# A change to a kernel

A Trainium2 kernel in raw Bass. Each change is traced through the code before it is run; then its result is given, and at the end why.

## The inputs

From the reference program:

~~~python
kernel_name = 'mk_hybrid_d1_jaxref_r8_0c09b9'
~~~

The reference program's inputs, by name, type and shape:

~~~text
L0_attn_a_x: float32 [8, 512, 128]
L0_attn_a_w_attn: float32 [384, 128]
L0_attn_a_w_proj: float32 [128, 128]
L0_attn_b_A_log: float32 [128, 16]
L0_attn_b_D: float32 [128]
L0_attn_b_dt_proj_w: float32 [128, 64]
L0_attn_b_dt_proj_b: float32 [128]
L0_attn_b_x_proj_w: float32 [64, 128]
L0_attn_b_B_proj_w: float32 [16, 128]
L0_attn_b_C_proj_w: float32 [16, 128]
L0_ffn_Wg: float32 [128, 8]
L0_ffn_W1: float32 [8, 128, 256]
L0_ffn_W2: float32 [8, 128, 256]
L0_ffn_W3: float32 [8, 256, 128]
~~~

## The kernel

This version passes the check below. Parts that the changes do not touch are left out, as marked.

~~~python
from contextlib import ExitStack
import numpy as np
import concourse.bass as bass
from concourse import mybir
ALU = mybir.AluOpType
ACT = mybir.ActivationFunctionType
AX_X = mybir.AxisListType.X
F32 = mybir.dt.float32
F16 = mybir.dt.float16
BF16 = mybir.dt.bfloat16
U32 = mybir.dt.uint32
I32 = mybir.dt.int32
P = 128
BATCH, T, C = 8, 512, 128
TILES = T // P
NT = BATCH * TILES
H, D = 16, 8
WINDOW = 64
QB = WINDOW
HG = 4
ROWS = 32
E, HID = 8, 256
HC = HID // P
NS = 16
DG = P // NS
G = C // DG
QUARTER, QUARTERS = 32, C // 32
SUBS = G // QUARTERS
RANK = 64
EPS = 1e-5
DT_MIN, DT_MAX = 0.001, 0.1
UP = 1024.0
W_UP = {"w1": 16.0, "w2": 8.0, "w3": 16.0}
Y_UP = W_UP["w2"] * W_UP["w3"]
E_MAX = 0.1052
LOG_POLY = np.polynomial.chebyshev.Chebyshev.interpolate(
    lambda e: np.log1p(e) / e, 5, domain=[1e-9, E_MAX]).convert(kind=np.polynomial.Polynomial).coef
RSQRT_LINKS = 12
MOMENT_LINKS = 1 + RSQRT_LINKS
STAT_LINKS = 2 * MOMENT_LINKS
def rsqrt(dve, chained, v, y, t, first):
    chained(dve.tensor_scalar(v, v, EPS, None, ALU.add), first + 1)
    chained(dve.tensor_scalar(t.bitcast(I32), v.bitcast(I32), 1, None, ALU.logical_shift_right), first + 2)
    dve.tensor_scalar(y.bitcast(I32), t.bitcast(I32), -1.0, float(0x5F3759DF), ALU.mult, ALU.add)
    chained(dve.tensor_scalar(v, v, -0.5, None, ALU.mult), first + 3)
    for k in range(3):
        chained(dve.tensor_tensor(t, y, y, ALU.mult), first + 4 + 3 * k)
        chained(dve.tensor_tensor(t, t, v, ALU.mult), first + 5 + 3 * k)
        chained(dve.scalar_tensor_tensor(y, t, 1.5, y, ALU.add, ALU.mult), first + 6 + 3 * k)
def moments(dve, chained, st, mv, rstd, tmp, t0, end, link):
    for t in range(t0, min(end, NT)):
        ins = dve.bn_aggr(mv[:, t, :], st[:, t, :])
    chained(ins, link + 1)
    rsqrt(dve, chained, mv[:, t0:end, 1], rstd[:, t0:end, 0], tmp[:, t0:end], link + 1)
def attention(nc, sb, psum, sem, X, K, W, loaded, x_loaded, st_out):
    assert E == BATCH
    PAD = QB
    PART = NT // 4
    AHEAD = TILES
    st = sb("a_st", [P, NT, 6], F32)
    mv = sb("a_mv", [P, NT + AHEAD, 2], F32)
# ... lines 62 to 66 left out
    rot_cos = sb("a_rot_cos", [P, 2 * C], F32)
    rot_sin = sb("a_rot_sin", [P, 2 * C], F32)
    rot = sb("a_rot", [P, 2 * C], F32)
    qs = sb("a_qs", [P, TILES, H * ROWS], F16)
    ks = sb("a_ks", [P, TILES, H * ROWS], F16)
# ... lines 72 to 79 left out
    yT = sb("a_yT", [P, C], F32)
    psS = [psum(f"a_psS{r}", [P, 512], F32) for r in range(HG)]
    psA = psum("a_psA", [P, 512], F32)
    psD = psum("a_psD", [P, 2 * HG, P], F16)
    psT = psum("a_psT", [P, 512], F32)
    psY = psum("a_psY", [P, 512], F32)
    made = sem("a_made")
    stats_ready = sem("a_stats_ready")
    start = sem("a_start")
    xn_ready = sem("a_xn_ready")
    xT_up = sem("a_xT_up")
    xT_ready = sem("a_xT_ready")
    qkv_up = sem("a_qkv_up")
    v_ready = sem("a_v_ready")
    rope_ready = sem("a_rope_ready")
    rot_ready = sem("a_rot_ready")
    hi_ready = sem("a_hi_ready")
# ... lines 97 to 116 left out
    w_low = sem("a_w_low")
    dve_step = sem("a_dve_step")
    HEADS = 24
    def per_head(stack, slot):
        return stack[:, slot, :].rearrange("p (h r) -> p h r", r=ROWS)
    with nc.Block() as block:
        @block.gpsimd
        def _(pool):
            pool.memset(xnT[:, 0:PAD], 0.0).then_inc(start, 1)
            pool.memset(qkT[:, :, 0:PAD], 0.0).then_inc(start, 1)
            pool.memset(v_sb[:], 0.0).then_inc(start, 1)
            pool.memset(qs[:], 0.0).then_inc(start, 1)
            pool.memset(ks[:], 0.0).then_inc(start, 1)
            pool.wait_ge(start, 5)
            pool.memset(v_sb[:, :, :, D:D + 1], 1.0).then_inc(start, 1)
            pool.memset(ks[:].rearrange("p s (h r) -> p (s h) r", r=ROWS)[:, :, HEADS:HEADS + 1], 1.0).then_inc(start, 1)
            def stack(n, i):
                pool.wait_ge(rope_ready, (n + 1) * 3)
                pool.wait_ge(hi_ready, n * 2)
                pool.wait_ge(lo_ready, n * 2)
                pool.tensor_tensor(rot[:], rot_cos[:], rot_sin[:], ALU.add).then_inc(rot_ready, 1)
                pool.wait_ge(hi_ready, (n + 1) * 2)
                pool.wait_ge(rot_ready, n + 1)
                for half, out, lo in ((0, per_head(qs, i), 8), (1, per_head(ks, i), 16)):
                    pool.tensor_tensor(out[:, :, lo:lo + 8], rot[:, half * C:(half + 1) * C].rearrange("p (h d) -> p h d", d=D),
                                       out[:, :, 0:8], ALU.subtract).then_inc(lo_ready, 1)
            def low_weights(e, k, n):
                pool.wait_ge(w_high, e * 3 + (k + 1))
                w, h, lo = (x[:, e].rearrange("p a c -> p (a c)") if n == "w3" else x[:, e, :]
                            for x in (W[n], W[n + "h"], W[n + "l"]))
                pool.tensor_tensor(lo, w, h, ALU.subtract).then_inc(w_low, 1)
            for n in range(3):
                stack(n, n)
            with pool.Fori(0, BATCH) as b:
                for i in range(TILES):
                    stack(b * TILES + (i + 3), (i + 3) % TILES)
                    if i > 0:
                        low_weights(b, i - 1, ("w1", "w2", "w3")[i - 1])
            pool.wait_ge(w_low, 3 * E)
        @block.scalar
        def _(act):
            act.wait_ge(start, 7)
            def turned(n, ni):
                act.wait_ge(xT_up, n + 1)
                act.copy(xnT[:, PAD + ni * P:PAD + (ni + 1) * P], psT[:, 0:P]).then_inc(xT_ready, 1)
            def step(t, i, ends=True, takes=True, scores=True):
                c, n, ni, a, ai = t + 1, t + 2, (i + 2) % TILES, t + 3, (i + 3) % TILES
                def exponentials(r):
                    if takes:
                        act.wait_ge(pv_up, c)
                        act.wait_ge(s2_up, c * HG + (r + 1))
                        act.activation(prob[:, r, :], psS[r][:], ACT.Exp, scale=float(D) ** -0.5).then_inc(p_ready, 1)
                if scores:
                    act.wait_ge(st_up, n + 1)
                    act.copy(qkT[:, :, PAD + ni * P:PAD + (ni + 1) * P], psD[:]).then_inc(qkT_ready, 1)
                if ends:
                    act.wait_ge(pv_up, t + 1)
                    act.copy(yc[:], psY[:]).then_inc(yc_ready, 1)
                if takes:
                    act.wait_ge(q2_up, c + 1)
                    act.copy(q2T[:], psD[:, 0:HG, :]).then_inc(q2_ready, 1)
                exponentials(0)
                if ends:
                    act.wait_ge(yT_up, t + 1)
                    act.copy(yT[:], psT[:, 0:P]).then_inc(yT_ready, 1)
                exponentials(1)
                act.wait_ge(rope_ready, (a + 1) * 3)
                act.copy(v_sb[:, 2 * ai:2 * ai + 2, :, 0:D],
                         psA[:, 256:512].rearrange("p (w h d) -> p w h d", w=2, d=D)).then_inc(v_ready, 1)
                exponentials(2)
                exponentials(3)
                act.wait_ge(rot_ready, a + 1)
                for half, out in ((0, per_head(qs, ai)), (1, per_head(ks, ai)[:, :, 0:16])):
                    act.copy(out.rearrange("p h (a d) -> p h a d", a=2)[:, :, :, 0:D],
                             rot[:, half * C:(half + 1) * C].rearrange("p (h d) -> p h d", d=D).unsqueeze(2)
                             .broadcast_to([P, H, 2, D])).then_inc(hi_ready, 1)
                turned(a + 1, (ai + 1) % TILES)
            def high_weights(e, n):
                w, h = (x[:, e].rearrange("p a c -> p (a c)") if n == "w3" else x[:, e, :] for x in (W[n], W[n + "h"]))
                act.mul(h, w, W_UP[n])
                act.mul(w, w, W_UP[n]).then_inc(w_high, 1)
            turned(0, 0)
            step(-3, 1, False, False, False)
            step(-2, 2, False, False)
            step(-1, 3, False)
            act.wait_ge(loaded["w"][0], loaded["w"][1])
            with act.Fori(0, BATCH) as b:
                for i in range(TILES):
                    step(b * TILES + i, i)
                    if i < 3:
                        high_weights(b, ("w1", "w2", "w3")[i])
        @block.vector
        def _(dve):
            def chained(ins, value):
                ins.then_inc(dve_step, 1)
                dve.wait_ge(dve_step, value)
            def stats(t0, end):
                dve.wait_ge(x_loaded, 16 * (-(-end // PART)))
                for t in range(t0, end):
                    dve.bn_stats(st[:, t, :], X[:, t, :]).then_inc(stats_ready, 1)
                dve.wait_ge(stats_ready, end)
            dve.wait_ge(*loaded["a"])
            dve.tensor_copy(K["ident_bf"][:], K["ident"][:]).then_inc(made, 1)
            dve.tensor_copy(K["masks_bf"][:], K["masks"][:]).then_inc(made, 1)
            dve.memset(mv[:, NT:, :], 1.0)
            stats(0, PART)
            dve.memset(pad[:], 0.0)
            moments(dve, chained, st, mv, rstd, tmp, 0, PART, 0)
            def norm(n):
                dve.wait_ge(xT_up, n)
                dve.tensor_scalar(xn[:], X[:, n, :], mv[:, n, 0:1], rstd[:, n, :], ALU.subtract, ALU.mult).then_inc(xn_ready, 1)
            def step(t, i, ends=True, takes=True, scores=True):
                c, n, ni, a, ai = t + 1, t + 2, (i + 2) % TILES, t + 3, (i + 3) % TILES
                if ends:
                    y = psY[:].rearrange("p (r g d) -> p g r d", r=HG, d=ROWS)
                    dve.wait_ge(y_up, t + 1)
                    dve.reciprocal(rden[:].rearrange("p (g r) -> p g r", r=HG), y[:, :, :, D]).then_inc(rden_ready, 1)
                    dve.wait_ge(rden_ready, t + 1)
                    dve.wait_ge(yT_up, t)
                    dve.tensor_tensor(yn[:].rearrange("p (g r d) -> p g r d", r=HG, d=D), y[:, :, :, 0:D],
                                      rden[:].rearrange("p (g r) -> p g r", r=HG).unsqueeze(3)
                                      .broadcast_to([P, HG, HG, D]), ALU.mult).then_inc(yn_ready, 1)
                qk = psA[:, 0:256].rearrange("p (h a d) -> p h a d", a=2, d=4)
                crossed = rot_sin[:].rearrange("p (h a d) -> p h a d", a=2, d=4)
                cos = K["cos"][:, ai, :].unsqueeze(1).broadcast_to([P, 4 * H, 4])
                sin = K["sin"][:, ai, :].unsqueeze(1).broadcast_to([P, 2 * H, 4])
                nsin = K["nsin"][:, ai, :].unsqueeze(1).broadcast_to([P, 2 * H, 4])
                dve.wait_ge(qkv_up, a + 1)
                dve.wait_ge(rot_ready, a)
                dve.tensor_tensor(rot_cos[:].rearrange("p (h d) -> p h d", d=4),
                                  psA[:, 0:256].rearrange("p (h d) -> p h d", d=4), cos, ALU.mult).then_inc(rope_ready, 1)
                dve.tensor_tensor(crossed[:, :, 0, :], qk[:, :, 1, :], sin, ALU.mult).then_inc(rope_ready, 1)
                dve.tensor_tensor(crossed[:, :, 1, :], qk[:, :, 0, :], nsin, ALU.mult).then_inc(rope_ready, 1)
                norm(a + 1)
                if ends:
                    dve.wait_ge(out_up, t + 1)
                    dve.tensor_tensor(X[:, t, :], X[:, t, :], psT[:, 0:C], ALU.add).then_inc(x_done, 1)
                if scores:
                    for r in range(HG):
                        dve.wait_ge(s1_up, n * HG + (r + 1))
                        dve.tensor_reduce(mx[:].rearrange("p (g r) -> p g r", r=HG)[:, :, r],
                                          psS[r][:].rearrange("p (g k) -> p g k", g=HG), AX_X, ALU.max).then_inc(s1_used, 1)
                    dve.wait_ge(s1_used, (n + 1) * HG)
                    dve.tensor_scalar(per_head(qs, ni)[:, :, HEADS], mx[:], -1.0, None, ALU.mult).then_inc(m_ready, 1)
                if ends:
                    dve.wait_ge(x_done, t + 1)
                    dve.bn_stats(st_out[:, t, :], X[:, t, :])
            norm(0)
            step(-3, 1, False, False, False)
            stats(PART, NT)
            dve.memset(pad[:], 0.0)
            step(-2, 2, False, False)
            moments(dve, chained, st, mv, rstd, tmp, PART, NT + AHEAD, MOMENT_LINKS)
            step(-1, 3, False)
            with dve.Fori(0, BATCH) as b:
                for i in range(TILES):
                    step(b * TILES + i, i)
        @block.tensor
        def _(pe):
            pe.wait_ge(start, 7)
            pe.wait_ge(made, 2)
            def masked(bank, mask):
                pe.matmul(bank[:], K["ident_bf"][:], mask.unsqueeze(1).broadcast_to([P, HG, P]), start=True, stop=True)
            def turn(n, t=None):
                pe.wait_ge(xn_ready, n + 1)
                if t is not None:
                    pe.wait_ge(x_done, t + 1)
                else:
                    pe.wait_ge(xT_ready, n)
                pe.transpose(psT[:, 0:P], xn[:], K["ident"][:]).then_inc(xT_up, 1)
            def step(t, i, ends=True, takes=True, scores=True):
                c, ci, n, ni, a, ai = t + 1, (i + 1) % TILES, t + 2, (i + 2) % TILES, t + 3, (i + 3) % TILES
# ... lines 289 to 314 left out
                def probabilities(r):
                    pe.wait_ge(q2_ready, c + 1)
                    pe.wait_ge(s1_used, c * HG + (r + 1))
                    masked(psS[r], K["mask_k"][:, 0 if ci == 0 else 1, :])
                    for g in range(HG):
                        for j in range(2):
                            w = 2 * ci + j
                            last = pe.matmul(psS[r][:, g * P + QB * j:g * P + QB * (j + 1)],
                                             qkT[ROWS * r:ROWS * r + HEADS + 1, HG + g, QB * w:QB * w + P],
                                             q2T[ROWS * r:ROWS * r + HEADS + 1, g, QB * j:QB * (j + 1)],
                                             start=False, stop=True, skip_group_check=True)
                    last.then_inc(s2_up, 1)
                def values(r):
                    pe.wait_ge(v_ready, c + 1)
                    pe.wait_ge(yn_ready, c)
                    pe.wait_ge(p_ready, c * HG + (r + 1))
                    for j in range(2):
                        for g in range(HG):
                            last = pe.matmul(psY[ROWS * g:ROWS * (g + 1), r * P + QB * j:r * P + QB * (j + 1)],
                                             v_sb[:, 2 * ci + j, HG * g + r, :],
                                             prob[:, r, g * P + QB * j:g * P + QB * (j + 1)], start=True, stop=True)
                    if r == HG - 1:
                        last.then_inc(pv_up, 1)
# ... lines 338 to 350 left out
                if takes:
                    probabilities(0)
                    if ends:
                        pe.wait_ge(yn_ready, t + 1)
                        pe.transpose(psT[:, 0:P], yn[:], K["ident"][:]).then_inc(yT_up, 1)
                    probabilities(1)
                for r in range(HG):
# ... lines 358 to 366 left out
                    if takes and r < HG - 2:
                        probabilities(r + 2)
                if not takes:
                    turn(a + 1)
            turn(0)
            step(-3, 1, False, False, False)
            step(-2, 2, False, False)
            step(-1, 3, False)
            with pe.Fori(0, BATCH) as b:
                for i in range(TILES):
                    step(b * TILES + i, i)
def mixture(nc, sb, psum, sem, X, K, W, tag, st, st_out=None, x_out=None):
    pad = sb(tag + "pad", [P, 1], F32)
# ... lines 380 to 414 left out
    h_ready = sem(tag + "h_ready")
# ... lines 416 to 421 left out
    FRONT = 9
    UNITS = E * HC
    NORM, TURN, LOGITS, GATES = 1, 2, 3, 6
    with nc.Block() as block:
        @block.vector
        def _(dve):
            dve.sem_inc(y_used, 2)
            def chained(ins, value):
                ins.then_inc(dve_step, 1)
                dve.wait_ge(dve_step, value)
            def norms(b):
                dve.wait_ge(xT_up, b)
                for i in range(TILES):
                    t = b * TILES + i
                    ins = dve.tensor_scalar(xn[:, i, :], X[:, t, :], mv[:, t, 0:1], rstd[:, t, :],
                                            ALU.subtract, ALU.mult)
                ins.then_inc(xn_ready, 1)
# ... lines 439 to 451 left out
            def gates(b, slot):
                s0 = b * FRONT + STAT_LINKS
                dve.wait_ge(th_ready, b + 1)
                half = 0.5 / Y_UP
                chained(dve.tensor_scalar(w12[:, :, 0], th[:], half, half, ALU.mult, ALU.add), s0 + 5)
                chained(dve.tensor_scalar(w12[:, :, 1], th[:], -half, half, ALU.mult, ALU.add), s0 + 6)
                every = [P, TILES, 2, E]
                chained(dve.tensor_tensor(pick[:], K["iota"][:].unsqueeze(1).unsqueeze(1).broadcast_to(every),
                                          idf[:].unsqueeze(3).broadcast_to(every), ALU.is_equal), s0 + 7)
                chained(dve.tensor_tensor(pick[:], pick[:], w12[:].unsqueeze(3).broadcast_to(every), ALU.mult), s0 + 8)
                chained(dve.tensor_tensor(gate[:, slot, :, :], pick[:, :, 0, :], pick[:, :, 1, :], ALU.add), s0 + 9)
            def hidden(b, n):
                dve.wait_ge(su_ready, b * UNITS + (n + 1))
                dve.wait_ge(v_up, b * UNITS + (n + 1))
                if n >= 2:
                    dve.wait_ge(hl_ready, b * UNITS + (n - 1))
                dve.tensor_tensor(hf[:, n % 2, :], su[:, n % 2, :], psV[n % 2][:], ALU.mult).then_inc(h_ready, 1)
            def collect(b, e, slot):
                dve.wait_ge(y_up, b * E + (e + 1))
                dve.wait_ge(y_used, b * E + (e + 2))
                for i in range(TILES):
                    ins = dve.scalar_tensor_tensor(X[:, b * TILES + i, :], psY[e % 2][:, i * P:(i + 1) * P],
                                                   gate[:, slot, i, e:e + 1], X[:, b * TILES + i, :],
                                                   ALU.mult, ALU.add)
                ins.then_inc(y_used, 1)
# ... lines 477 to 502 left out
        def _(pool):
            def low_x(b, slot):
                pool.wait_ge(xT_ready, b * 2 + 2)
                pool.tensor_tensor(xl[:, slot, :], xnT[:], xh[:, slot, :], ALU.subtract).then_inc(xl_ready, 1)
            def low(b, n):
                pool.wait_ge(hh_ready, b * UNITS + (n + 1))
                pool.tensor_tensor(hl[:, n % 4, :], hf[:, n % 2, :], hh[:, n % 4, :], ALU.subtract).then_inc(hl_ready, 1)
            low_x(0, 0)
            for n in range(HC):
                low(0, n)
            with pool.Fori(0, BATCH // 2) as b2:
                for half in range(2):
                    for e in range(E):
                        for c in range(HC):
                            low(b2 * 2 + half, (e + 1) * HC + c)
                        if e == TURN:
                            low_x(b2 * 2 + (half + 1), (half + 1) % 2)
        @block.scalar
        def _(act):
            def turned(b, slot):
                act.wait_ge(xT_up, b + 1)
                act.wait_ge(xl_ready, b)
                act.copy(xnT[:], psT[:]).then_inc(xT_ready, 1)
                act.copy(xh[:, slot, :], psT[:]).then_inc(xT_ready, 1)
            def gap_tanh(b):
                act.wait_ge(gap_ready, b + 1)
                act.activation(th[:], gap[:], ACT.Tanh, scale=0.5).then_inc(th_ready, 1)
            def silu(b, n):
                act.wait_ge(u_up, b * UNITS + (n + 1))
                if n >= 2:
                    act.wait_ge(h_ready, b * UNITS + (n - 1))
                act.activation(su[:, n % 2, :], psU[n % 2][:], ACT.Silu, scale=1.0 / W_UP["w1"]).then_inc(su_ready, 1)
            def high(b, n):
                act.wait_ge(h_ready, b * UNITS + (n + 1))
                if n >= 4:
                    act.wait_ge(y_up, b * E + (n // HC - 1))
                elif n >= 2:
                    act.wait_ge(y_up, b * E)
                act.copy(hh[:, n % 4, :], hf[:, n % 2, :]).then_inc(hh_ready, 1)
            turned(0, 0)
            gap_tanh(0)
            for n in range(HC):
                silu(0, n)
                high(0, n)
            with act.Fori(0, BATCH // 2) as b2:
                for half in range(2):
                    b = b2 * 2 + half
                    for e in range(E):
                        for c in range(HC):
                            silu(b, (e + 1) * HC + c)
                        for c in range(HC):
                            high(b, (e + 1) * HC + c)
                        if e == TURN:
                            turned(b2 * 2 + (half + 1), (half + 1) % 2)
                        if e == LOGITS + 2:
                            gap_tanh(b2 * 2 + (half + 1))
        @block.tensor
        def _(pe):
            def turn(b):
                pe.wait_ge(xn_ready, b + 1)
                for i in range(TILES):
                    ins = pe.transpose(psT[:, i * P:(i + 1) * P], xn[:, i, :], K["ident"][:])
                ins.then_inc(xT_up, 1)
            def logits(b):
                pe.wait_ge(xT_ready, b * 2 + 1)
                for i in range(TILES):
                    ins = pe.matmul(psL[:, i * E:(i + 1) * E], xnT[:, i * P:(i + 1) * P], W["g"][:], start=True, stop=True)
                ins.then_inc(lg_up, 1)
            def thrice(out, wh, wl, slot):
                pe.matmul(out, wh, xh[:, slot, :], start=True, stop=False)
                pe.matmul(out, wh, xl[:, slot, :], start=False, stop=False)
                return pe.matmul(out, wl, xh[:, slot, :], start=False, stop=True)
            def up(b, e, slot):
                for c in range(HC):
                    n, ee, cols = e * HC + c, e % E, slice(c * P, (c + 1) * P)
                    if n >= 2:
                        pe.wait_ge(su_ready, b * UNITS + (n - 1))
                    thrice(psU[n % 2][:], W["w1h"][:, ee, cols], W["w1l"][:, ee, cols], slot).then_inc(u_up, 1)
                    if n >= 2:
                        pe.wait_ge(h_ready, b * UNITS + (n - 1))
                    thrice(psV[n % 2][:], W["w2h"][:, ee, cols], W["w2l"][:, ee, cols], slot).then_inc(v_up, 1)
            def down(b, e):
                pe.wait_ge(hl_ready, b * UNITS + (e + 1) * HC)
                pe.wait_ge(y_used, b * E + (e + 1))
                for i in range(TILES):
                    out = psY[e % 2][:, i * P:(i + 1) * P]
                    for c in range(HC):
                        s, tok = (e * HC + c) % 4, slice(i * P, (i + 1) * P)
                        pe.matmul(out, hh[:, s, tok], W["w3h"][:, e, c, :], start=(c == 0), stop=False)
                        pe.matmul(out, hh[:, s, tok], W["w3l"][:, e, c, :], start=False, stop=False)
                        ins = pe.matmul(out, hl[:, s, tok], W["w3h"][:, e, c, :], start=False, stop=(c == HC - 1))
                ins.then_inc(y_up, 1)
            turn(0)
            logits(0)
            pe.wait_ge(xl_ready, 1)
            up(0, 0, 0)
            with pe.Fori(0, BATCH // 2) as b2:
                for half in range(2):
                    b = b2 * 2 + half
                    for e in range(E):
                        if e == E - 1:
                            pe.wait_ge(xl_ready, b2 * 2 + (half + 2))
                        up(b, e + 1, half if e < E - 1 else (half + 1) % 2)
                        down(b, e)
                        if e == TURN - 1:
                            turn(b2 * 2 + (half + 1))
                        if e == LOGITS:
                            logits(b2 * 2 + (half + 1))
        if x_out is not None:
            @block.sync
            def _(sp):
                with sp.Fori(0, BATCH) as b:
                    sp.wait_ge(y_used, b * E + (E + 2))
                    sp.dma_start(x_out[:, bass.ds(b * TILES, TILES), :], X[:, bass.ds(b * TILES, TILES), :]).then_inc(stored, 16)
                sp.wait_ge(stored, 16 * BATCH)
def log_factors():
    roots = np.roots(LOG_POLY[::-1])
    real = [r.real for r in roots if abs(r.imag) < 1e-9]
    pairs = [(r.real, r.imag ** 2) for r in roots if r.imag > 1e-9]
    assert len(real) == 1 and len(pairs) == 2
    return float(LOG_POLY[-1]), float(real[0]), [(float(a), float(b)) for a, b in pairs]
def scan(nc, sb, psum, sem, X, K, W, loaded, st, st_out):
# ... lines 625 to 634 left out
    dx = sb("s_dx", [P, T], F32)
    halves = sb("s_halves", [P, 4, T], F16)
    spreads = sb("s_spreads", [P, 2, QUARTERS, T], F16)
    Brep = sb("s_Brep", [P, 2, T], F32)
    Crep = sb("s_Crep", [P, 2, T], F32)
    abar = sb("s_abar", [P, 4, T], F32)
    dbx = sb("s_dbx", [P, 2, T], F32)
    hst = sb("s_hst", [P, 4, T], F32)
    hc = sb("s_hc", [P, 8, T], F32)
    yT = sb("s_yT", [P, T], F32)
    lead, root, pairs = log_factors()
    D_diag = sb("s_D_diag", [P, P], F32)
    shift = sb("s_shift", [P, 3], F32)
    psE = [psum(f"s_psE{i}", [P, 512], F32) for i in range(2)]
    psX = [psum(f"s_psX{i}", [P, 512], F32) for i in range(4)]
# ... lines 650 to 652 left out
    made = sem("s_made")
# ... lines 654 to 659 left out
    hi_ready = sem("s_hi_ready")
# ... lines 661 to 665 left out
    dbx_ready = sem("s_dbx_ready")
    h_ready = sem("s_h_ready")
# ... lines 668 to 671 left out
    x_done = sem("s_x_done")
    dve_step = sem("s_dve_step")
    LINKS = 6
    MOVES = 16 * 4 * QUARTERS
    LAG = 6
    Y, OUT, ADD = G + LAG, G + LAG + 1, G + LAG + 1
    BODY = {"norm": 8, "turn": 12, "r": 13, "z": 14, "squares": 14, "deltas": (14, 15, 16, 17, 19), "high": 17, "B": 20, "C": 21}
    HEAD = {"norm": 0, "turn": 1, "r": 2, "z": 3, "squares": 3, "deltas": (3, 4, 5, 6, 7), "high": 6, "B": 4, "C": 5}
    FIRST = ADD + 1 - G
    assert FIRST == BODY["norm"] and FIRST > HEAD["deltas"][-1]
    def turns(eng, steps):
        steps(0, 0, 0, FIRST, 1, HEAD)
        with eng.Fori(0, BATCH // 2 - 1) as b2:
            for half in range(2):
                steps(b2 * 2 + half, half, FIRST, G + FIRST, b2 * 2 + (half + 2), BODY)
        steps(BATCH - 2, 0, FIRST, G + FIRST, None, {})
        steps(BATCH - 1, 1, FIRST, G + FIRST, None, {})
    def has(b, g):
        return not isinstance(b, int) or b * G + g < BATCH * G
    with nc.Block() as block:
        @block.vector
        def _(dve):
            dve.memset(shift[:, 0:1], -pairs[0][0])
            dve.memset(shift[:, 1:2], -pairs[1][0])
            dve.memset(shift[:, 2:3], pairs[1][1])
            dve.wait_ge(*loaded["s"])
            dve.tensor_scalar(D_diag[:], K["ident"][:], W["D"][:], None, ALU.mult).then_inc(made, 1)
            def chained(ins, value):
                ins.then_inc(dve_step, 1)
                dve.wait_ge(dve_step, value)
            def norms(b):
                dve.wait_ge(xT_up, b)
                for i in range(TILES):
                    t = b * TILES + i
                    ins = dve.tensor_scalar(xn[:, i, :], X[:, t, :], mv[:, t, 0:1], rstd[:, t, :],
                                            ALU.subtract, ALU.mult)
                ins.then_inc(xn_ready, 1)
            def deltas(b, slot, k):
                at = STAT_LINKS + b * LINKS
                if k == 0:
# ... lines 712 to 723 left out
                elif k == 4:
                    dve.wait_ge(hi_ready, b * 2 + 2)
                    dve.wait_ge(spreads_ready, b * MOVES)
                    for n, whole in enumerate((dlt, dx)):
                        dve.scalar_tensor_tensor(halves[:, 2 * n + 1, :], whole[:], UP, halves[:, 2 * n, :],
                                                 ALU.mult, ALU.subtract).then_inc(lo_ready, 1)
            def drive(b, g, slot):
                dve.wait_ge(x_up, b * G + (g + 1))
                if g % G == 0:
                    dve.wait_ge(proj_used, b * 4 + (g // G * 4 + 3))
                if g >= 2:
                    dve.wait_ge(h_ready, b * G + (g - 1))
                dve.tensor_tensor(dbx[:, g % 2, :], psX[g % 4][:], Brep[:, slot, :], ALU.mult).then_inc(dbx_ready, 1)
            def states(b, g):
                dve.wait_ge(a_ready, b * G + (g + 1))
                dve.wait_ge(dbx_ready, b * G + (g + 1))
                if g >= 4:
                    dve.wait_ge(hc_ready, b * G + (g - 3))
                dve.tensor_tensor_scan(hst[:, g % 4, :], abar[:, g % 4, :], dbx[:, g % 2, :], 0.0,
                                       ALU.mult, ALU.add).then_inc(h_ready, 1)
            def steps(b, half, first, end, n, at):
                for g in range(first, end):
                    if has(b, g):
                        drive(b, g, (half + g // G) % 2)
                    if g >= 1 and has(b, g - 1):
                        states(b, g - 1)
                    if g == at.get("norm"):
                        norms(n)
                    if g in at.get("deltas", ()):
                        deltas(n, (half if first else 1), at["deltas"].index(g))
                    if g == ADD:
                        dve.wait_ge(o_up, b + 1)
                        rows = X[:, bass.ds(b * TILES, TILES), :]
                        dve.tensor_tensor(rows, rows, psT[:].rearrange("p (i c) -> p i c", c=C), ALU.add).then_inc(x_done, 1)
                        dve.wait_ge(x_done, b + 1)
                        for i in range(TILES):
                            dve.bn_stats(st_out[:, b * TILES + i, :], X[:, b * TILES + i, :])
            moments(dve, chained, st, mv, rstd, tmp, 0, TILES, 0)
            norms(0)
            dve.wait_ge(A_ready, 1)
            dve.tensor_scalar(W["A"][:], W["A"][:], -1.0 / UP, None, ALU.mult).then_inc(A_ready, 1)
            moments(dve, chained, st, mv, rstd, tmp, TILES, NT, MOMENT_LINKS)
            for k in range(5):
# ... lines 767 to 769 left out
        def _(pool):
            def steps(b, half, first, end, n, at):
                for g in range(first, end):
                    if not has(b, g):
                        break
                    pool.wait_ge(h_ready, b * G + (g + 1))
                    if g % G == 0:
                        pool.wait_ge(proj_used, b * 4 + (g // G * 4 + 4))
                    if g >= 8:
                        pool.wait_ge(gathered, b * SUBS + (g // QUARTERS - 1))
                    pool.tensor_tensor(hc[:, g % 8, :], hst[:, g % 4, :], Crep[:, (half + g // G) % 2, :],
                                       ALU.mult).then_inc(hc_ready, 1)
            turns(pool, steps)
        @block.sync
        def _(sp):
            def move(b, slot):
                for n, ready, count in ((0, hi_ready, 1), (2, hi_ready, 2), (1, lo_ready, 1), (3, lo_ready, 2)):
                    sp.wait_ge(ready, b * 2 + count)
                    for q in range(QUARTERS):
                        sp.dma_start(spreads[QUARTER * n:QUARTER * (n + 1), slot, q, :],
                                     halves[QUARTER * q:QUARTER * (q + 1), n, :]).then_inc(spreads_ready, 16)
            move(0, 0)
            with sp.Fori(0, BATCH // 2 - 1) as b2:
                for half in range(2):
                    move(b2 * 2 + (half + 1), (half + 1) % 2)
            move(BATCH - 1, 1)
            sp.wait_ge(spreads_ready, BATCH * MOVES)
        @block.scalar
        def _(act):
            act.wait_ge(*loaded["s"])
            act.activation(W["A"][:], W["A"][:], ACT.Exp).then_inc(A_ready, 1)
            def turned(b, slot):
                act.wait_ge(xT_up, b + 1)
                act.copy(xnT[:, slot, :], psT[:]).then_inc(xT_ready, 1)
            def projected(b, slot, k):
                act.wait_ge(proj_up, b * 4 + (k + 1))
                if k == 0:
                    ins = act.copy(rT[:], psT[0:RANK, :])
                elif k == 1:
                    act.wait_ge(lo_ready, b * 2)
                    ins = act.activation(ez[:], psT[:], ACT.Exp, bias=W["dtb"][:])
                elif k == 2:
                    ins = act.mul(Brep[:, slot, :], psT[:], 1.0 / UP)
                else:
                    ins = act.copy(Crep[:, slot, :], psT[:])
                ins.then_inc(proj_used, 1)
            def squares(b):
                act.wait_ge(dve_step, STAT_LINKS + b * LINKS + 1)
                act.wait_ge(made, 1)
                act.activation(sq[:, 0, :], ez[:], ACT.Square, bias=shift[:, 0:1])
                act.activation(sq[:, 1, :], ez[:], ACT.Square, bias=shift[:, 1:2]).then_inc(sq_ready, 1)
                act.wait_ge(sq_ready, b * 2 + 1)
                act.activation(sq[:, 1, :], sq[:, 1, :], ACT.Identity, bias=shift[:, 2:3]).then_inc(sq_ready, 1)
            def high(b):
                for n, whole in enumerate((dlt, dx)):
                    act.wait_ge(dve_step, STAT_LINKS + b * LINKS + 5 + n)
                    act.wait_ge(spreads_ready, b * MOVES)
                    act.mul(halves[:, 2 * n, :], whole[:], UP).then_inc(hi_ready, 1)
            def steps(b, half, first, end, n, at):
                slot = (half if first else 1)
                for g in range(first, end):
                    if has(b, g):
                        act.wait_ge(e_up, b * G + (g + 1))
                        if g >= 4:
                            act.wait_ge(h_ready, b * G + (g - 3))
                        act.activation(abar[:, g % 4, :], psE[g % 2][:], ACT.Exp, scale=W["A"][:, g % G:g % G + 1]).then_inc(a_ready, 1)
                    if g == at.get("turn"):
                        if first:
                            act.wait_ge(gathered, b * SUBS + 1)
                        turned(n, slot)
                    for k, part in enumerate(("r", "z", "B", "C")):
                        if g == at.get(part):
                            if first and part == "C":
                                act.wait_ge(hc_ready, b * G + G)
                            projected(n, slot, k)
                    if g == at.get("squares"):
                        squares(n)
                    if g == at.get("high"):
                        high(n)
                    if g == Y:
                        act.wait_ge(gathered, b * SUBS + SUBS)
                        act.copy(yT[:], psY[:]).then_inc(y_ready, 1)
            turned(0, 0)
            for k in range(4):
# ... lines 854 to 860 left out
        def _(pe):
            pe.wait_ge(*loaded["s"])
            pe.wait_ge(made, 1)
            def turn(b, o=None):
                pe.wait_ge(xn_ready, b + 1)
                if o is not None:
                    pe.wait_ge(x_done, o)
                else:
                    pe.wait_ge(proj_used, b * 4)
                for i in range(TILES):
                    ins = pe.transpose(psT[:, i * P:(i + 1) * P], xn[:, i, :], K["ident"][:])
                ins.then_inc(xT_up, 1)
            def project(b, slot, k):
                if k == 0:
                    pe.wait_ge(xT_ready, b + 1)
                pe.wait_ge(proj_used, b * 4 + k)
                if k == 0:
                    ins = pe.matmul(psT[0:RANK, :], W["xpT"][:], xnT[:, slot, :], start=True, stop=True)
                elif k == 1:
                    ins = pe.matmul(psT[:], W["dtT"][:], rT[:], start=True, stop=True)
                else:
                    ins = pe.matmul(psT[:], W["BT" if k == 2 else "CT"][:], xnT[:, slot, :], start=True, stop=True)
                ins.then_inc(proj_up, 1)
            def spread(b, g, slot):
                q, sub = g % QUARTERS, g % G // QUARTERS
                if g % G == 0:
                    pe.wait_ge(spreads_ready, (b + (g // G + 1)) * MOVES)
                if g >= 2:
                    pe.wait_ge(a_ready, b * G + (g - 1))
                if g >= 4:
                    pe.wait_ge(dbx_ready, b * G + (g - 3))
                for rows, bank, up in ((slice(0, P // 2), psE[g % 2], e_up), (slice(P // 2, P), psX[g % 4], x_up)):
                    pe.matmul(bank[:], K["sel"][rows, sub * P:(sub + 1) * P], spreads[rows, slot, q, :],
                              start=True, stop=True).then_inc(up, 1)
            def gather(b, g, slot):
                pe.wait_ge(hc_ready, b * G + (g + QUARTERS))
                if g % G == 0:
                    pe.wait_ge(y_ready, b + g // G)
                    pe.matmul(psY[:], D_diag[:], xnT[:, slot, :], start=True, stop=True)
                for k in range(g, g + QUARTERS):
                    q, sub = k % QUARTERS, k % G // QUARTERS
                    ins = pe.matmul(psY[QUARTER * q:QUARTER * (q + 1), :], K["selT"][:, sub * QUARTER:(sub + 1) * QUARTER],
                                    hc[:, k % 8, :], start=False, stop=True, skip_group_check=True)
                ins.then_inc(gathered, 1)
            def steps(b, half, first, end, n, at):
                for g in range(first, end):
                    if has(b, g):
                        spread(b, g, (half + g // G) % 2)
                    k = g - LAG
                    if k >= 0 and k % QUARTERS == QUARTERS - 1 and has(b, k):
                        gather(b, k - (QUARTERS - 1), (half + k // G) % 2)
                    if g == at.get("turn"):
                        turn(n, b if first else None)
                    for k, part in enumerate(("r", "z", "B", "C")):
                        if g == at.get(part):
                            project(n, (half if first else 1), k)
                    if g == OUT:
                        pe.wait_ge(y_ready, b + 1)
                        if n is not None:
                            pe.wait_ge(proj_used, (b + 3) * 4)
                        for i in range(TILES):
                            ins = pe.transpose(psT[:, i * P:(i + 1) * P], yT[:, i * P:(i + 1) * P], K["ident"][:])
                        ins.then_inc(o_up, 1)
# ... lines 924 to 927 left out
def build(nc, x_in, x_out, dram, phases=4):
    with ExitStack() as outer:
        def keep(name, shape, dt):
            return outer.enter_context(nc.sbuf_tensor(name, shape, dt))
        def sem(name):
            return outer.enter_context(nc.semaphore(name))
        X = keep("X", [P, NT + TILES, C], F32)
        K = {n: keep("k_" + n, list(s), dt) for n, s, dt in (
# ... lines 936 to 938 left out
        ident_bf = keep("ident_bf", [P, P], BF16)
        masks_bf = keep("masks_bf", [P, 2, 2, P], BF16)
        W = {n: keep("w_" + n, list(s), F32) for n, s in (
# ... lines 942 to 947 left out
        groups = {
            "a": ("ident", "masks", "ident16", "qkvT", "cos", "sin", "nsin", "projT"),
            "w": ("w1", "w2", "w3", "g", "iota"),
            "s": ("A", "D", "dtb", "xpT", "dtT", "BT", "CT", "sel", "selT"),
        }
        loaded = {g: (sem("loaded_" + g), 16 * len(names)) for g, names in groups.items()}
        x_loaded = sem("x_loaded")
        st = [keep(f"st{k}", [P, NT, 6], F32) for k in range(2)]
        with nc.Block() as block:
            xin = x_in.rearrange("(t p) c -> p t c", p=P)
            @block.sync
            def _(sp):
                def load(names, signal):
                    for n in names:
                        sp.dma_start((K[n] if n in K else W[n])[:], dram[n]).then_inc(signal, 16)
                for q in range(4):
                    part = slice(q * NT // 4, (q + 1) * NT // 4)
                    sp.dma_start(X[:, part, :], xin[:, part, :]).then_inc(x_loaded, 16)
                    if q == 0:
                        load(groups["a"], loaded["a"][0])
                for g in "ws":
                    load(groups[g], loaded[g][0])
            @block.vector
            def _(dve):
                dve.memset(X[:, NT:NT + TILES, :], 0.0)
        K["ident_bf"] = ident_bf
        K["masks_bf"], K["mask_q"], K["mask_k"] = masks_bf, masks_bf[:, 0], masks_bf[:, 1]
        def stage(n, fn, *args):
            if phases < n:
                return
            with ExitStack() as ctx:
                def sb(name, shape, dt):
                    return ctx.enter_context(nc.sbuf_tensor(name, shape, dt))
                def psum(name, shape, dt):
                    return ctx.enter_context(nc.psum_tensor(name, shape, dt))
                fn(nc, sb, psum, sem, X, K, W, *args)
        xo = x_out.rearrange("(t p) c -> p t c", p=P)
        stage(1, attention, loaded, x_loaded, st[0])
        stage(2, mixture, "f_", st[0], st[1])
        stage(3, scan, loaded, st[1], st[0])
        stage(4, mixture, "g_", st[0], None, xo)
        if phases < 4:
            stored = sem("stored")
            with nc.Block() as block:
                @block.sync
                def _(sp):
                    sp.dma_start(xo, X[:, 0:NT, :]).then_inc(stored, 16)
                    sp.wait_ge(stored, 16)
def constants():
    f = np.float32
# ... lines 998 to 1009 left out
    NEG = -1e30
    sel = (p[:, :, None] % QUARTER == DG * np.arange(SUBS)[None, :, None] + k[:, None, :] // NS)
    sel_t = (np.arange(QUARTER)[None, None, :] == DG * np.arange(SUBS)[None, :, None] + p[:, :, None] // NS)
    return {
# ... lines 1014 to 1016 left out
        "iota": np.tile(np.arange(E, dtype=f), (P, 1)),
        "sel": sel.reshape(P, SUBS * P).astype(np.float16), "selT": sel_t.reshape(P, SUBS * QUARTER).astype(f),
    }
PHASES = 4
def kernel(**inputs):
# ... lines 1022 to 1024 left out
    lay = {
# ... lines 1026 to 1033 left out
        "BT": np.tile(a["L0_attn_b_B_proj_w"].T, (1, DG)), "CT": np.tile(a["L0_attn_b_C_proj_w"].T, (1, DG)),
# ... lines 1035 to 1038 left out
    dram = {n[:-5]: nc.dram_tensor(n, v.shape, mybir.dt.from_np(v.dtype), kind="ExternalInput").ap() for n, v in arrays.items()}
    out = nc.dram_tensor("out_dram", (BATCH * T, C), F32, kind="ExternalOutput").ap()
# ... lines 1041 to 1044 left out
~~~

## The check

Each version is built for the chip and then run in the instruction-level simulator with its race detector on. The run must end, and the outputs must be finite and agree with the reference within bounds. A version can fail by a data race, a semaphore race, a deadlock, NaN or inf, wrong values, a read of memory that it has not written, or a refusal by the build. The simulator fills memory that was never written with NaN and refuses most reads of bytes that still belong to an earlier tile.

## Change 1, to the kernel above

~~~diff
--- before.py
+++ after.py
@@ -132,11 +132,14 @@
             pool.memset(ks[:].rearrange("p s (h r) -> p (s h) r", r=ROWS)[:, :, HEADS:HEADS + 1], 1.0).then_inc(start, 1)
             def stack(n, i):
                 pool.wait_ge(rope_ready, (n + 1) * 3)
-                pool.wait_ge(hi_ready, n * 2)
                 pool.wait_ge(lo_ready, n * 2)
                 pool.tensor_tensor(rot[:], rot_cos[:], rot_sin[:], ALU.add).then_inc(rot_ready, 1)
+                pool.wait_ge(rot_ready, n + 1)
+                for half, out in ((0, per_head(qs, i)), (1, per_head(ks, i)[:, :, 0:16])):
+                    pool.tensor_copy(out.rearrange("p h (a d) -> p h a d", a=2)[:, :, :, 0:D],
+                                     rot[:, half * C:(half + 1) * C].rearrange("p (h d) -> p h d", d=D).unsqueeze(2)
+                                     .broadcast_to([P, H, 2, D])).then_inc(hi_ready, 1)
                 pool.wait_ge(hi_ready, (n + 1) * 2)
-                pool.wait_ge(rot_ready, n + 1)
                 for half, out, lo in ((0, per_head(qs, i), 8), (1, per_head(ks, i), 16)):
                     pool.tensor_tensor(out[:, :, lo:lo + 8], rot[:, half * C:(half + 1) * C].rearrange("p (h d) -> p h d", d=D),
                                        out[:, :, 0:8], ALU.subtract).then_inc(lo_ready, 1)
@@ -185,11 +188,6 @@
                          psA[:, 256:512].rearrange("p (w h d) -> p w h d", w=2, d=D)).then_inc(v_ready, 1)
                 exponentials(2)
                 exponentials(3)
-                act.wait_ge(rot_ready, a + 1)
-                for half, out in ((0, per_head(qs, ai)), (1, per_head(ks, ai)[:, :, 0:16])):
-                    act.copy(out.rearrange("p h (a d) -> p h a d", a=2)[:, :, :, 0:D],
-                             rot[:, half * C:(half + 1) * C].rearrange("p (h d) -> p h d", d=D).unsqueeze(2)
-                             .broadcast_to([P, H, 2, D])).then_inc(hi_ready, 1)
                 turned(a + 1, (ai + 1) % TILES)
             def high_weights(e, n):
                 w, h = (x[:, e].rearrange("p a c -> p (a c)") if n == "w3" else x[:, e, :] for x in (W[n], W[n + "h"]))
@@ -215,9 +213,6 @@
                 for t in range(t0, end):
                     dve.bn_stats(st[:, t, :], X[:, t, :]).then_inc(stats_ready, 1)
                 dve.wait_ge(stats_ready, end)
-            dve.wait_ge(*loaded["a"])
-            dve.tensor_copy(K["ident_bf"][:], K["ident"][:]).then_inc(made, 1)
-            dve.tensor_copy(K["masks_bf"][:], K["masks"][:]).then_inc(made, 1)
             dve.memset(mv[:, NT:, :], 1.0)
             stats(0, PART)
             dve.memset(pad[:], 0.0)
@@ -262,6 +257,9 @@
                     dve.wait_ge(x_done, t + 1)
                     dve.bn_stats(st_out[:, t, :], X[:, t, :])
             norm(0)
+            dve.wait_ge(*loaded["a"])
+            dve.tensor_copy(K["ident_bf"][:], K["ident"][:]).then_inc(made, 1)
+            dve.tensor_copy(K["masks_bf"][:], K["masks"][:]).then_inc(made, 1)
             step(-3, 1, False, False, False)
             stats(PART, NT)
             dve.memset(pad[:], 0.0)
@@ -274,7 +272,7 @@
         @block.tensor
         def _(pe):
             pe.wait_ge(start, 7)
-            pe.wait_ge(made, 2)
+            pe.wait_ge(*loaded["a"])
             def masked(bank, mask):
                 pe.matmul(bank[:], K["ident_bf"][:], mask.unsqueeze(1).broadcast_to([P, HG, P]), start=True, stop=True)
             def turn(n, t=None):
@@ -370,6 +368,7 @@
                     turn(a + 1)
             turn(0)
             step(-3, 1, False, False, False)
+            pe.wait_ge(made, 2)
             step(-2, 2, False, False)
             step(-1, 3, False)
             with pe.Fori(0, BATCH) as b:
@@ -638,7 +637,7 @@
     Brep = sb("s_Brep", [P, 2, T], F32)
     Crep = sb("s_Crep", [P, 2, T], F32)
     abar = sb("s_abar", [P, 4, T], F32)
-    dbx = sb("s_dbx", [P, 2, T], F32)
+    dbx = sb("s_dbx", [P, 4, T], F32)
     hst = sb("s_hst", [P, 4, T], F32)
     hc = sb("s_hc", [P, 8, T], F32)
     yT = sb("s_yT", [P, T], F32)
@@ -675,7 +674,7 @@
     MOVES = 16 * 4 * QUARTERS
     LAG = 6
     Y, OUT, ADD = G + LAG, G + LAG + 1, G + LAG + 1
-    BODY = {"norm": 8, "turn": 12, "r": 13, "z": 14, "squares": 14, "deltas": (14, 15, 16, 17, 19), "high": 17, "B": 20, "C": 21}
+    BODY = {"norm": 8, "turn": 12, "r": 13, "z": 14, "squares": 14, "deltas": (14, 15, 16, 17, 19), "high": 17, "B": 19, "C": 20}
     HEAD = {"norm": 0, "turn": 1, "r": 2, "z": 3, "squares": 3, "deltas": (3, 4, 5, 6, 7), "high": 6, "B": 4, "C": 5}
     FIRST = ADD + 1 - G
     assert FIRST == BODY["norm"] and FIRST > HEAD["deltas"][-1]
@@ -731,15 +730,15 @@
                 dve.wait_ge(x_up, b * G + (g + 1))
                 if g % G == 0:
                     dve.wait_ge(proj_used, b * 4 + (g // G * 4 + 3))
-                if g >= 2:
-                    dve.wait_ge(h_ready, b * G + (g - 1))
-                dve.tensor_tensor(dbx[:, g % 2, :], psX[g % 4][:], Brep[:, slot, :], ALU.mult).then_inc(dbx_ready, 1)
+                if g >= 4:
+                    dve.wait_ge(h_ready, b * G + (g - 3))
+                dve.tensor_tensor(dbx[:, g % 4, :], psX[g % 4][:], Brep[:, slot, :], ALU.mult).then_inc(dbx_ready, 1)
             def states(b, g):
                 dve.wait_ge(a_ready, b * G + (g + 1))
                 dve.wait_ge(dbx_ready, b * G + (g + 1))
                 if g >= 4:
                     dve.wait_ge(hc_ready, b * G + (g - 3))
-                dve.tensor_tensor_scan(hst[:, g % 4, :], abar[:, g % 4, :], dbx[:, g % 2, :], 0.0,
+                dve.tensor_tensor_scan(hst[:, g % 4, :], abar[:, g % 4, :], dbx[:, g % 4, :], 0.0,
                                        ALU.mult, ALU.add).then_inc(h_ready, 1)
             def steps(b, half, first, end, n, at):
                 for g in range(first, end):
~~~

### Trace

1. The hunks, in order.
 - Pool `stack`: drops the wait `hi_ready, n * 2`, moves the `rot_ready, n + 1` wait up, and adds two `pool.tensor_copy` from `rot` into `qs`/`ks`, each incrementing `hi_ready`.
 - Scalar `step`: drops the `rot_ready, a + 1` wait and the two copies.
 - Vector: the `loaded["a"]` wait and the `ident_bf`/`masks_bf` copies move from the start to after `norm(0)`.
 - Tensor: the first `made` wait becomes `loaded["a"]`; `made, 2` moves after `step(-3)`.
 - Scan: `dbx` goes from 2 to 4 slots; `BODY` "B" from 20 to 19, "C" from 21 to 20; `drive` and `states` index `g % 4`, and `drive` waits `h_ready, b*G + (g-3)` from `g >= 4`.

2. Are the new Pool copies legal, and do they write the old bytes? All operands are in SBUF; the Trainium skill's GPSIMD reference lists `tensor_copy` for that engine and bars only PSUM. For `qs`, `(a d)` splits 32 into 2 by 16, so columns 0-7 and 16-23 are written; for `ks`, 16 splits into 2 by 8, columns 0-15. The input is h, a repeated a, d: three free dims, as on Scalar before. The later subtract fills `qs` 8-15 and `ks` 16-23. The layout is unchanged.

3. Does the subtract read finished high parts? Stack 0: `rot_ready` reaches 1, both copies raise `hi_ready` to 2, then `pool.wait_ge(hi_ready, (n + 1) * 2)` waits for 2. The copies themselves sit behind `rot_ready, n + 1`. That matters, since the copies read the `rot` that Pool itself has just written. Both reads after writes have waits.

4. Can stack n+1 overwrite `rot` while stack n reads it? The dropped wait asked for `hi_ready >= n*2`. Pool already passed exactly that value inside the previous stack before its subtracts, and `lo_ready, n * 2` covers the subtracts. Middle trip n=10: `hi_ready` 20 was met in stack 9, `lo_ready` 20 is awaited now. Vector's rewrite of `rot_cos` still waits `rot_ready, a`.

5. Can a Pool copy hit `qs[ai]` while PE still reads tile t-1 from that slot (a = t+3, so a-4 = t-1)? Scalar used to carry this order by its own waits. Now it must come through `rope_ready, (n + 1) * 3`. Vector's rope(a) waits `qkv_up, a + 1`. The projection of a needs `xnT` for tile a, which comes from `turn(a)`, whose transpose waits `x_done` of step t-1 or later prologue work. The second use of tile t-1 (`q2T`, c = t-1) belongs to PE step t-2, since `act.wait_ge(q2_up, c + 1)` and `probabilities` pair it with that step. The TensorE page says matmuls start and complete in program order, so `qkv_up` from a later step implies those reads ended. The exact transposes lie in left-out PE lines; the printed waits fix their step.

6. Initial memsets: `pool.wait_ge(start, 5)` orders the `qs`/`ks` clears before the copies. The memset of `ks` column 24 is not waited on by Pool, but the copies touch columns 0-15 only, and PE waits `start, 7`. Disjoint bytes.

7. Did Scalar lose anything else with `rot_ready`? The next action, `turned(a+1)`, overwrites an `xnT` slot; Scalar has just passed `rope_ready, (a + 1) * 3`, behind `qkv_up, a + 1`, so PE finished reading for a. Nothing Scalar reads there comes from Pool. PE's wait for the stacked operands is left out; a wait on `lo_ready` suffices, because `lo_ready` follows Pool's own `hi_ready` wait. One engine now raises `hi_ready`, in order.

8. Pool deadlock? At trip i Pool runs stack(b*4+i+3), then waits the weights made at the end of Scalar step i-1. That step needs stacked tiles only up to t+2, already issued. The last trip, n = 34, matches Vector's a = 31+3. No cycle appears.

9. Moved constants. Does anything before the new place read them? `stats`, `moments` and `norm(0)` use X, `st`, `mv`, `rstd`. Vector's `step(-3)` reads `cos`, `sin`, `nsin` after the moved wait. PE's `turn(0)` uses `K["ident"]`, now covered by `loaded["a"]` (8 names, 128, the full sum of that group's DMAs). PE's `step(-3)` has `takes=False, scores=False`; `masked` is the printed user of `ident_bf`, in `probabilities`, guarded by `takes`. The scores part is left out but carries that flag. `made` reaches 2 before Vector's step(-3), without needing PE step(-3): `norm(0)` waits `xT_up, 0`. So no deadlock.

10. `dbx` rotation: g=0..3 need no wait; g=4 waits `h_ready >= 1`, meaning scan 0 ended; g=15 waits 12, scans 0-11, and slot 3 was scan 11's. At g=16 slot 0 waits 13, scan 12. G=16 is a multiple of 4, so the next batch continues evenly. `states` reads `g % 4` behind `dbx_ready, g+1`. `hst` reuse still waits `hc_ready, g-3`. The growth is 4 KiB per partition; small, and the full sum cannot be formed.

11. "B" at 19: Scalar writes `Brep[half]` for b+2, last read by drive 15 of b. Scalar's exponent at g=19 waits `h_ready, b*G + 16`, so scan 15 ended, and it had waited `dbx_ready` 16. That holds at exactly the edge, with no slack but complete. PE's project B needs `proj_used` n*4+2, raised at Scalar g=14.

12. "C" at 20: Scalar explicitly waits `hc_ready, b*G + G`, so Pool's reads of the old `Crep` are done. Pool's g=15 needs `gathered` b*4+2, which PE issues at g=13; its `h_ready` 16 comes from Vector g=16, whose `proj_used` target was met a batch earlier. PE's project C precedes gather(12) at g=21, and that gather reads neither `psT` nor `Crep`. At OUT (23), `proj_used, (b + 3) * 4` still guards `psT`. No cycle.

13. Weighing: no fault was found. The riskiest access is Pool's `qs`/`ks` overwrite, ordered by `dve.wait_ge(qkv_up, a + 1)` feeding `rope_ready`; next is `Brep` at g=19, closed by `act.wait_ge(h_ready, b * G + (g - 3))`. Residual doubt lies in the omitted PE lines. The forecast is that the version passes.

Verdict before the run: it passes the check (chance of passing: 85 in 100).

### Result

The version failed with a semaphore race.

~~~text
SemaphoreRace: DVE (I-477) waits for semaphore $103 x_loaded >= 16, which can be met by SP (I-52) (incremented it to 16) and also by SP (I-63) (incremented it to 64): on hardware the wait may pass after either.
~~~

## Trying a fix

The message sets DVE's wait `x_loaded >= 16` in `stats(0, PART)` against two SP DMAs: I-52, count 16, the first quarter, and I-63, count 64, likely the fourth. All four share `x_loaded`; nothing orders their completions across DMA engines, so engine counts of later quarters can fill 16 before quarter 0 has landed. Formerly DVE first passed `dve.wait_ge(*loaded["a"])`; those loads are issued between quarters 0 and 1, which likely settled the first 16. The change moved that wait behind `norm(0)`. A repair can make 16 mean quarter 0 alone. Putting the wait back would also do but undo the early statistics, so quarter 0 gets its own semaphore. The other three total 48, awaited in full by `stats(PART, NT)`; the moved `loaded["a"]` waits ask for a full 128.

~~~diff
--- before.py
+++ after.py
@@ -210,5 +210,5 @@
                 dve.wait_ge(dve_step, value)
             def stats(t0, end):
-                dve.wait_ge(x_loaded, 16 * (-(-end // PART)))
+                dve.wait_ge(x_loaded[min(t0, 1)], 16 if t0 == 0 else 16 * 3)
                 for t in range(t0, end):
                     dve.bn_stats(st[:, t, :], X[:, t, :]).then_inc(stats_ready, 1)
@@ -951,5 +951,5 @@
         }
         loaded = {g: (sem("loaded_" + g), 16 * len(names)) for g, names in groups.items()}
-        x_loaded = sem("x_loaded")
+        x_loaded = (sem("x_first"), sem("x_loaded"))
         st = [keep(f"st{k}", [P, NT, 6], F32) for k in range(2)]
         with nc.Block() as block:
@@ -962,5 +962,5 @@
                 for q in range(4):
                     part = slice(q * NT // 4, (q + 1) * NT // 4)
-                    sp.dma_start(X[:, part, :], xin[:, part, :]).then_inc(x_loaded, 16)
+                    sp.dma_start(X[:, part, :], xin[:, part, :]).then_inc(x_loaded[min(q, 1)], 16)
                     if q == 0:
                         load(groups["a"], loaded["a"][0])
~~~

Each semaphore is now awaited at its complete total, 16 and then 48, so no uncounted increment is left to satisfy either wait. `norm(0)` and `norm(1)` to `norm(3)` read tiles of quarter 0 only, and later tiles follow the second wait. One semaphore more should fit, though the full count is not printed. The larger risk is a hidden race in the Pool copies or the earlier `Brep` and `Crep` writes; their printed waits hold. Chance of passing: 85 in 100.

The patched version passed the check.

The pass confirms that giving the first quarter its own semaphore cures the refused wait: the first-quarter wait counts one DMA, the later one the other three. The patched version was not run on a chip. The patch adds no wait and keeps the whole change, at the price of one semaphore. The Pool copies, the `dbx` slots and the earlier `Brep` and `Crep` writes passed only together; no run tested one of them alone. No other printed line needs the same repair.

## Why change 1 failed

The rule that decides the case: an increment that a wait did not count is safe when it is ordered after the wait, or after the increments that the wait counted. The later quarters' increments were neither. In the passing kernel `dve.wait_ge(*loaded["a"])` stood first. By the Trainium skill's DMA page an engine's semaphore increment lands only after its earlier writes, so the full count of loads issued after quarter 0 implied that quarter 0 had landed: `ident` and each part of X fill 128 partitions, and so use all 16 engines. The wait for 16 was then already met by quarter 0 itself, and no later increment could let it pass early.

A chip could be harmed (not run): the DMA page measured later DMAs' early engine increments filling a shared count, so `bn_stats` could read X tiles before they land.

The trace in hindsight. Step 9 failed. It asked of the moved wait only "Does anything before the new place read them?", meaning the constants, and then listed that "`stats`, `moments` and `norm(0)` use X" without asking which wait orders the load of X. It assumed that `loaded["a"]` guarded only the tensors of its own group. Step 13's "no fault was found" followed from this: it weighed the Pool copies and `Brep`, and never the wait on the load of X.

With the move, Vector's first wait on a DMA became `dve.wait_ge(x_loaded, 16 * (-(-end // PART)))` with `end` = 8, a part of what the four loads of X add. A look at `build`, where `load(groups["a"], loaded["a"][0])` stands inside the loop over those loads, would have shown both the shared semaphore and the order that the moved wait had supplied.

The scan recounts in steps 10 to 12 agree with the code: `dbx` slots, `h_ready` and `gathered` values. They do not touch the failing wait.

To carry over. When a change moves or drops a wait on one DMA group, check every later wait below the full total of a semaphore shared by several DMAs: the moved wait may have been what ordered the counted ones before it.
